# A change to a kernel

A Trainium2 kernel in Tile. Each change is traced through the code before it is run; then its result is given, and at the end why.

## The inputs

From the reference program:

~~~python
kernel_name = 'mk_decoder_postln_d2_seqx_r4_c6a919'
~~~

The reference program's inputs, by name, type and shape:

~~~text
x: float32 [32, 100, 256]
ctx_1024: float32 [32, 361, 256]
mask_BxSxS2_ff1: float32 [32, 100, 361]
mask_BxS2_ff1: float32 [32, 361]
L0_attn_w_qkv: float32 [768, 256]
L0_attn_w_conv1: float32 [256]
L0_xattn_W_k: float32 [256, 256]
L0_xattn_b_k: float32 [256]
L0_xattn_W_o: float32 [256, 256]
L0_xattn_b_o: float32 [256]
L0_ffn_Wg: float32 [256, 1]
L0_ffn_Wq: float32 [256, 256]
L0_ffn_Wk: float32 [256, 256]
L0_ffn_Wv: float32 [256, 256]
L0_ffn_Wo: float32 [256, 256]
L1_attn_Wq: float32 [256, 256]
L1_attn_bq: float32 [256]
L1_attn_Wk: float32 [256, 256]
L1_attn_bk: float32 [256]
L1_attn_Wv: float32 [256, 256]
L1_attn_bv: float32 [256]
L1_attn_Wo: float32 [256, 256]
L1_attn_bo: float32 [256]
L1_xattn_Wq: float32 [256, 256]
L1_xattn_bq: float32 [256]
L1_xattn_Wk: float32 [256, 256]
L1_xattn_bk: float32 [256]
L1_xattn_Wv: float32 [256, 256]
L1_xattn_bv: float32 [256]
L1_xattn_Wo: float32 [256, 256]
L1_xattn_bo: float32 [256]
L1_ffn_w_int8: int32 [256, 256]
L1_ffn_weight_scale: float32 []
L1_ffn_bias: float32 [256]
~~~

## The kernel

This version passes the check below. Parts that the changes do not touch are left out, as marked.

~~~python
import math
from contextlib import ExitStack
import concourse.bass as bass
import concourse.tile as tile
from concourse import mybir
from concourse.masks import make_identity
from concourse._compat import with_exitstack
F32 = mybir.dt.float32
I32 = mybir.dt.int32
AF = mybir.ActivationFunctionType
ALU = mybir.AluOpType
AX = mybir.AxisListType
# ... lines 13 to 18 stand in the diff
TOPK = S // 2
SLOT = 64
HALF_BAND = 64
KC = [(0, 128), (128, 128), (256, 105)]
EPS_LN = 1e-5
# ... lines 24 to 29 left out
def decoder_kernel(ctx: ExitStack, tc: tile.TileContext, a: dict, out: bass.AP):
    nc = tc.nc
    const = ctx.enter_context(tc.tile_pool(name="const", bufs=1))
    wp = ctx.enter_context(tc.tile_pool(name="weights", bufs=1))
    small = ctx.enter_context(tc.tile_pool(name="small", bufs=3))
    mm = ctx.enter_context(tc.tile_pool(name="mm", bufs=4, space=bass.MemoryType.PSUM))
    scp = ctx.enter_context(tc.tile_pool(name="scp", bufs=2, space=bass.MemoryType.PSUM))
    def bank(name):
        return mm.tile([P, 512], F32, tag="mm", name=name)
    ident = const.tile([P, P], F32, name="ident")
    make_identity(nc, ident)
    mhalf = const.tile([P, G], F32, name="mhalf")
    nc.gpsimd.memset(mhalf, -0.5)
    ones = const.tile([P, S], F32, name="ones")
    nc.gpsimd.memset(ones, 1.0)
    band = const.tile([S, S], F32, name="band")
    nc.gpsimd.memset(band, 0.0)
    for sign in (1, -1):
        nc.gpsimd.affine_select(
            out=band, in_=band, compare_op=ALU.is_ge, fill=NEG, base=HALF_BAND,
            pattern=[[sign, S]], channel_multiplier=-sign,
# ... lines 51 to 53 left out
    nc.gpsimd.affine_select(
        out=lower, in_=lower, compare_op=ALU.is_gt, fill=0.0, base=0,
        pattern=[[-1, S]], channel_multiplier=1,
    )
    slot_i = const.tile([S, TOPK], I32, name="slot_i")
    nc.gpsimd.iota(slot_i, pattern=[[1, TOPK]], base=0, channel_multiplier=0)
    slots = const.tile([S, SLOT], F32, name="slots")
    nc.gpsimd.memset(slots, -1.0)
    nc.vector.tensor_copy(slots[:, :TOPK], slot_i)
    blk = const.tile([P, 8, DH], F32, name="blk")
    nc.gpsimd.memset(blk, 1.0)
    nc.gpsimd.affine_select(
        out=blk, in_=blk, compare_op=ALU.is_ge, fill=0.0, base=0,
        pattern=[[-DH, 8], [0, DH]], channel_multiplier=1,
    )
    nc.gpsimd.affine_select(
        out=blk, in_=blk, compare_op=ALU.is_ge, fill=0.0, base=DH - 1,
        pattern=[[DH, 8], [0, DH]], channel_multiplier=-1,
    )
    par = const.tile([P, 2], F32, name="par")
    nc.vector.tensor_reduce(
        par, blk[:, :, 0:1].rearrange("p (q j) o -> p j (q o)", j=2), AX.X, ALU.add
    )
    halves = const.tile([2 * TOPK, 2], F32, name="halves")
    nc.gpsimd.memset(halves, 1.0)
    nc.gpsimd.affine_select(
        out=halves[:, 0:1], in_=halves[:, 0:1], compare_op=ALU.is_ge, fill=0.0, base=TOPK - 1,
        pattern=[[0, 1]], channel_multiplier=-1,
    )
    nc.gpsimd.affine_select(
        out=halves[:, 1:2], in_=halves[:, 1:2], compare_op=ALU.is_ge, fill=0.0, base=-TOPK,
        pattern=[[0, 1]], channel_multiplier=1,
    )
# ... lines 87 to 95 stand in the diff
        nc.scalar.dma_start(t, a[name])
        return t
    def load_row(pool, name):
        t = pool.tile([S, D], F32, name="r_" + name)
        nc.scalar.dma_start(t, a[name].partition_broadcast(S))
# ... lines 101 to 131 stand in the diff
            e = pa.tile([B, n], F32, name="e_" + name)
            s = pa.tile([B, 1], F32, name="s_" + name)
            nc.scalar.activation(e, src, AF.Exp, bias=nm, accum_out=s)
            r = pa.tile([B, 1], F32, name="rs_" + name)
# ... lines 136 to 198 stand in the diff
        pav = bank("pav")
# ... lines 200 to 231 stand in the diff
    bo0 = load_row(wp, "L0_xattn_b_o")
    wgf = load_row(wp, "L0_ffn_Wg")
    wqf = load_w(wp, "wqf", a["L0_ffn_Wq"])
    wkf = load_w(wp, "wkf", a["L0_ffn_Wk"])
    wvf = load_w(wp, "wvf", a["L0_ffn_Wv"])
    wof = load_w(wp, "wof", a["L0_ffn_Wo"])
    wqa = load_w(wp, "wqa", a["L1_attn_WqT"])
    wka = load_w(wp, "wka", a["L1_attn_WkT"])
    wva = load_w(wp, "wva", a["L1_attn_WvT"])
    woa = load_w(wp, "woa", a["L1_attn_WoT"])
    bqa = load_col(wp, "L1_attn_bq")
    bka = load_col(wp, "L1_attn_bk")
    bva = load_row(wp, "L1_attn_bv")
    boa = load_row(wp, "L1_attn_bo")
    b_ffn = load_row(wp, "L1_ffn_bias")
    lseq = wp.tile([B, S2], F32, name="lseq")
    with tc.tile_pool(name="pw", bufs=1) as pw:
        sm = pw.tile([B, S2], F32, name="sm")
        nc.sync.dma_start(sm, a["mask_BxS2_ff1"])
        smc = pw.tile([B, S2], F32, name="smc")
        nc.vector.tensor_scalar_max(smc, sm, LN_MIN)
        nc.scalar.activation(smc, smc, AF.Ln)
        nc.vector.tensor_scalar(sm, sm, 0.0, NEG, ALU.is_equal, ALU.mult)
        nc.vector.tensor_add(lseq, sm, smc)
        wqT = load_w(pw, "wqT1", a["L1_xattn_WqT"])
        wkT1 = load_w(pw, "wkT1", a["L1_xattn_WkT"])
        wvT1 = load_w(pw, "wvT1", a["L1_xattn_WvT"])
        wo1 = load_w(pw, "wo1", a["L1_xattn_Wo"])
# ... lines 260 to 263 left out
        def product(lhs, rhs, name):
            t = wp.tile([P, 2, D], F32, name=name)
            pp = bank("p" + name)
# ... lines 267 to 272 left out
        def product_col(lhs, col, name):
            t = wp.tile([P, 2], F32, name=name)
            pp = bank("p" + name)
            for m in range(2):
                for k in range(2):
                    nc.tensor.matmul(pp[:, m : m + 1], lhs[:, k, chunk(m)], col[:, k : k + 1],
                                     start=(k == 0), stop=(k == 1))
            nc.vector.tensor_copy(t, pp[:, 0:2])
            return t
        wqk1 = product(wqT, wkT1, "wqk1")
        wvo1 = product(wvT1, wo1, "wvo1")
        bqk1 = product_col(wkT1, bq1, "bqk1")
        wqb1 = product_col(wqT, bk1, "wqb1")
        def spread_col(col, name):
            t = pw.tile([P, 2, S], F32, name=name)
            for k in range(2):
                nc.vector.tensor_scalar_mul(t[:, k, :], ones, col[:, k : k + 1])
# ... lines 290 to 294 left out
        bqbk = wp.tile([S, 1], F32, name="bqbk")
        nc.vector.tensor_copy(bqbk, pbb[:S, 0:1])
# ... lines 297 to 300 left out
        bvo1 = wp.tile([S, D], F32, name="bvo1")
        nc.vector.tensor_tensor(bvo1, pbo[:S, :D], bo1, ALU.add)
        wi = pw.tile([P, 2, D], I32, name="wi")
        nc.scalar.dma_start(wi, a["L1_ffn_wT"].rearrange("(k p) o -> p k o", p=P))
        ws = pw.tile([P, 1], F32, name="ws")
# ... lines 306 to 325 stand in the diff
            for b in range(G):
                nc.tensor.transpose(pt[:, k * GS + b * S : k * GS + (b + 1) * S], x[:, b, chunk(k)], ident[:S, :S])
        t = wk.tile([P, 2, GS], F32, tag="xT", name="xT_" + name)
        nc.scalar.copy(t.rearrange("p k n -> p (k n)"), pt[:, : 2 * GS])
        return t
    def plus_bias(x, bias, name):
        t = wk.tile([S, G, D], F32, tag="xb", name="xb_" + name)
        for b in range(G):
            nc.gpsimd.tensor_tensor(t[:, b, :], x[:, b, :], bias, ALU.add)
        return t
    def new_y(name):
        return wk.tile([S, G, D], F32, tag="y", name="y_" + name)
    def cross_attention(g, xT, w_qk, b_qk, row_vec, row_const, logs, scale, w_out, name):
        s = state[g]
        pq = bank("pq_" + name)
        for m in range(2):
            for k in range(2):
                nc.tensor.matmul(pq[:, m * GS : (m + 1) * GS], w_qk[:, k, chunk(m)], xT[:, k, :],
                                 start=(k == 0), stop=(k == 1))
        qk = wk.tile([P, 2, GS], F32, tag="qk", name="qk_" + name)
        if b_qk is None:
            nc.scalar.copy(qk.rearrange("p k n -> p (k n)"), pq[:, : 2 * GS])
        else:
            for m in range(2):
                nc.scalar.activation(qk[:, m, :], pq[:, m * GS : (m + 1) * GS], AF.Identity, bias=b_qk[:, m : m + 1])
        prb = bank("prb_" + name)
        for b in range(G):
            for k in range(2):
                nc.tensor.matmul(prb[:S, b : b + 1], xT[:, k, b * S : (b + 1) * S], row_vec[:, k : k + 1],
                                 start=(k == 0), stop=(k == 1))
        rb = small.tile([S, G], F32, tag="rb", name="rb_" + name)
        if row_const is None:
            nc.vector.tensor_copy(rb, prb[:S, 0:G])
        else:
            nc.vector.tensor_scalar_add(rb, prb[:S, 0:G], row_const)
# ... lines 361 to 367 stand in the diff
            sc = ps[:S, :S2]
            for k in range(2):
                nc.tensor.matmul(sc, qk[:, k, b * S : (b + 1) * S], ctxT[:, k, :],
                                 start=(k == 0), stop=(k == 1 and logs is None))
            e = wk.tile([S, S2], F32, tag="e", name=f"e_{name}_{b}")
            if logs is not None:
                bb = g * G + b
                nc.tensor.matmul(sc, ident[:B, bb : bb + 1].to_broadcast([B, S]), lseq, start=False, stop=True)
                nc.vector.scalar_tensor_tensor(e, sc, rb[:, b : b + 1], logs[:, b, :], ALU.add, ALU.add)
                nc.vector.tensor_reduce(mx[:, b : b + 1], e, AX.X, ALU.max)
            else:
# ... lines 379 to 396 stand in the diff
        for b in range(G):
# ... lines 398 to 403 stand in the diff
            nc.vector.scalar_tensor_tensor(y[:, b, :], pf[:S, b * D : (b + 1) * D], rinv[:, b : b + 1], xb[:, b, :],
                                           ALU.mult, ALU.add)
    def layer0_cross(g):
        s = state[g]
        x = s["x"]
        s["ctxT"] = []
        for b in range(G):
            t = cxp.tile([P, 2, S2], F32, tag="ctxT", name=f"ctxT{g}_{b}")
            for k in range(2):
                pt = bank(f"pc{g}_{b}_{k}")
# ... lines 414 to 419 stand in the diff
        nc.vector.tensor_scalar_max(logs, cm, LN_MIN)
# ... lines 421 to 432 stand in the diff
                nc.scalar.activation(dst[:, :, j, :], src, AF.Copy, scale=par[:, j : j + 1])
            else:
                for m in range(2):
                    nc.vector.tensor_scalar(dst[:, m, j, :], src[:, m, :], bias[:, m : m + 1], par[:, j : j + 1],
                                            ALU.add, ALU.mult)
    def layer0_routed(g):
        s = state[g]
        x = s["x"]
        lg = small.tile([S, G], F32, tag="lg", name=f"lg{g}")
        rank = small.tile([S, G, 2], F32, tag="rank", name=f"rank{g}")
        junk = wk.tile([S, D], F32, tag="junk", bufs=1, name=f"junk{g}")
        wide = wk.tile([S, G, S], F32, tag="wide", bufs=1, name=f"wide{g}")
        pl = bank(f"plg{g}")
        for b in range(G):
# ... lines 447 to 452 stand in the diff
                                    accum_out=rank[:, b, 0:1])
            nc.vector.scalar_tensor_tensor(junk[:, S : 2 * S], row, lg[:, b : b + 1], lower, ALU.is_equal, ALU.mult,
                                           accum_out=rank[:, b, 1:2])
        rk = small.tile([S, G], F32, tag="rk", name=f"rk{g}")
        nc.vector.tensor_reduce(rk, rank, AX.X, ALU.add)
        gate = small.tile([S, G], F32, tag="gate", name=f"gate{g}")
# ... lines 459 to 464 stand in the diff
        psel = bank(f"psel{g}")
# ... lines 466 to 500 stand in the diff
                pv[: 2 * TOPK, b * D : (b + 1) * D].rearrange("p (q j e) -> p q j e", q=8, j=2),
# ... lines 502 to 508 stand in the diff
                r = slice(32 * (2 * h + ii), 32 * (2 * h + ii) + 32)
                for m in range(2):
                    for b in range(G):
                        nc.tensor.matmul(
                            sc[b * SLOT : (b + 1) * SLOT, ii, m * 2 * TOPK : (m + 1) * 2 * TOPK],
                            q[r, m, b * SLOT : (b + 1) * SLOT],
                            kk[r, m, :, b * SLOT : b * SLOT + TOPK], start=True, stop=True,
                        )
            sv = sc[:, :, : 4 * TOPK].rearrange("p i (q n) -> p i q n", n=TOPK)
            mx = small.tile([P, 8], F32, tag="fmx", name=f"fmx{g}_{h}")
            nc.vector.tensor_reduce(mx.rearrange("p (i q) -> p i q", i=2), sv, AX.X, ALU.max)
            e = wk.tile([P, 8, TOPK], F32, tag="fe", name=f"fe{g}_{h}")
            nc.vector.tensor_tensor(
                e.rearrange("p (i q) n -> p i q n", i=2), sv,
# ... lines 523 to 556 stand in the diff
                nc.tensor.matmul(pf[:S, b * D : (b + 1) * D], oT[:, b, m * S : (m + 1) * S], wof[:, m, :],
                                 start=(m == 0), stop=(m == 1))
# ... lines 559 to 569 stand in the diff
            for m in range(2):
# ... lines 571 to 596 stand in the diff
                    r = slice(32 * (2 * h + ii), 32 * (2 * h + ii) + 32)
                    for m in range(2):
                        nc.tensor.matmul(sc[:S, ii, m * GS : (m + 1) * GS], q[r, m, b * S : (b + 1) * S],
                                         kk[r, m, :, b * S : (b + 1) * S], start=True, stop=True)
                e = wk.tile([S, 8, S], F32, tag="ae", name=f"ae{g}_{b}_{h}")
                nc.vector.tensor_tensor(
                    e.rearrange("p (i q) n -> p i q n", i=2),
                    sc[:S, :, : 4 * S].rearrange("p i (q n) -> p i q n", n=S),
                    band.unsqueeze(1).unsqueeze(1).to_broadcast([S, 2, 4, S]), ALU.add,
                )
                mx = small.tile([S, 8], F32, tag="amx", name=f"amx{g}_{b}_{h}")
# ... lines 608 to 629 stand in the diff
                nc.tensor.matmul(pf[:S, b * D : (b + 1) * D], oT[:, k, b * S : (b + 1) * S], woa[:, k, :],
                                 start=(k == 0), stop=(k == 1))
# ... lines 632 to 646 stand in the diff
        xb = plus_bias(x, b_ffn, f"q{g}")
        ss = small.tile([S, G], F32, tag="ss", name=f"ss{g}")
        xn = wk.tile([S, G, D], F32, tag="xn", bufs=1, name=f"xn{g}")
        for b in range(G):
            nc.scalar.activation(xn[:, b, :], x[:, b, :], AF.Square, accum_out=ss[:, b : b + 1])
        nc.vector.tensor_scalar(ss, ss, 1.0 / D, EPS_RMS, ALU.mult, ALU.add)
        rs = small.tile([S, G], F32, tag="rms", name=f"rms{g}")
# ... lines 654 to 659 stand in the diff
        qs = small.tile([S, G], F32, tag="qs", name=f"qs{g}")
        nc.vector.reciprocal(qs, am)
        nc.vector.tensor_scalar_mul(qs, qs, 127.0)
        qi = small.tile([S, G], F32, tag="qi", name=f"qi{g}")
        nc.vector.reciprocal(qi, qs)
        for b in range(G):
            nc.vector.tensor_scalar(xn[:, b, :], xn[:, b, :], qs[:, b : b + 1], ROUND, ALU.mult, ALU.add)
# ... lines 667 to 673 stand in the diff
                nc.tensor.matmul(pf[:S, b * D : (b + 1) * D], xT[:, k, b * S : (b + 1) * S], wdq[:, k, :],
                                 start=(k == 0), stop=(k == 1))
        y = new_y(f"q{g}")
# ... lines 677 to 692 stand in the diff
    import concourse.bacc as _bacc
    import concourse.tile as _tile
    from concourse import mybir as _mybir
    from concourse.bass_utils import run_bass_kernel_spmd as _run
    i = {k: _np.asarray(v) for k, v in inputs.items()}
    given = {n: i[n] for n in (
        "x", "ctx_1024", "mask_BxSxS2_ff1", "mask_BxS2_ff1", "L0_attn_w_qkv", "L0_xattn_W_k",
# ... lines 700 to 724 left out
~~~

## The check

Each version is built for the chip and then run in the instruction-level simulator with its race detector on. The run must end, and the outputs must be finite and agree with the reference within bounds. A version can fail by a data race, a semaphore race, a deadlock, NaN or inf, wrong values, a read of memory that it has not written, or a refusal by the build. The simulator fills memory that was never written with NaN and refuses most reads of bytes that still belong to an earlier tile. Tile gives a tile its slot at its first write; tiles of one tag take their slots in the order in which the code first writes them, while other ready work may be reordered; a deadlock over slots is found when the kernel is built.

## Change 1, to the kernel above

~~~diff
--- before.py
+++ after.py
@@ -13,6 +13,7 @@
 B, S, S2, D = 32, 100, 361, 256
 P = 128
 H, DH = 16, 16
+E1 = DH + 1
 G = 2
 NG = B // G
 GS = G * S
@@ -87,9 +88,24 @@
     x_all = const.tile([S, B, D], F32, name="x_all")
     for i in range(0, B, 8):
         nc.sync.dma_start(x_all[:, i : i + 8, :], a["x"][i : i + 8].rearrange("b n d -> n b d"))
-    def load_w(pool, name, src, eng=None):
+    cxp = ctx.enter_context(tc.tile_pool(name="cxp", bufs=4 * G))
+    state: dict = {}
+    def load_group(g):
+        s = state[g] = {"ctx": [], "x": x_all[:, g * G : (g + 1) * G, :]}
+        for b in range(G):
+            bb = g * G + b
+            c = cxp.tile([P, 3, D], F32, tag="ctx", name=f"ctx{bb}")
+            nc.sync.dma_start(c[:, 0:2, :], a["ctx_1024"][bb, 0 : 2 * P].rearrange("(c p) d -> p c d", p=P))
+            nc.sync.dma_start(c[: KC[2][1], 2, :], a["ctx_1024"][bb, 2 * P : S2])
+            s["ctx"].append(c)
+        m = cxp.tile([S, G, S2], F32, tag="cm", bufs=2, name=f"cm{g}")
+        nc.sync.dma_start(m, a["mask_BxSxS2_ff1"][g * G : (g + 1) * G].rearrange("b n k -> n b k"))
+        s["cm"] = m
+    load_group(0)
+    load_group(1)
+    def load_w(pool, name, src):
         t = pool.tile([P, 2, D], F32, name=name)
-        (eng or nc.scalar).dma_start(t, src.rearrange("(k p) o -> p k o", p=P))
+        nc.scalar.dma_start(t, src.rearrange("(k p) o -> p k o", p=P))
         return t
     def load_col(pool, name):
         t = pool.tile([P, 2], F32, name="c_" + name)
@@ -101,31 +117,41 @@
         return t
     def chunk(m):
         return slice(m * P, (m + 1) * P)
+    agent_tok = wp.tile([B, S], F32, name="agent_tok")
+    agent_v = wp.tile([B, D], F32, name="agent_v")
     with tc.tile_pool(name="pa", bufs=1) as pa:
         wq = load_w(pa, "wq0", a["L0_attn_w_qkv"][0:D])
         w1 = load_col(pa, "L0_attn_w_conv1")
         wkT = load_w(pa, "wkT0", a["L0_attn_wkT"])
         wv = load_w(pa, "wv0", a["L0_attn_w_qkv"][2 * D : 3 * D])
         wvT = load_w(pa, "wvT0", a["L0_attn_wvT"])
+        eye = pa.tile([P, B, B], F32, name="eye")
+        nc.gpsimd.memset(eye, 1.0)
+        nc.gpsimd.affine_select(out=eye, in_=eye, compare_op=ALU.is_equal, fill=0.0, base=0,
+                                pattern=[[1, B], [-1, B]], channel_multiplier=0)
+        w1s = pa.tile([P, 2, S], F32, name="w1s")
+        for k in range(2):
+            nc.vector.tensor_scalar_mul(w1s[:, k, :], ones, w1[:, k : k + 1])
         pu = bank("pu")
-        for m in range(2):
-            for k in range(2):
-                nc.tensor.matmul(pu[:, m : m + 1], wq[:, k, chunk(m)], w1[:, k : k + 1],
-                                 start=(k == 0), stop=(k == 1))
-        u = pa.tile([P, 2], F32, name="u")
-        nc.vector.tensor_copy(u, pu[:, 0:2])
-        xT = pa.tile([P, 2, B * S], F32, name="xT_all")
-        for i in range(0, B, 4):
-            for k in range(2):
-                pt = bank(f"pxT{i}_{k}")
-                for j in range(4):
-                    nc.tensor.transpose(pt[:, j * S : (j + 1) * S], x_all[:, i + j, chunk(k)], ident[:S, :S])
-                if k == 0:
-                    nc.vector.tensor_copy(xT[:, k, i * S : (i + 4) * S], pt[:, : 4 * S])
-                else:
-                    nc.scalar.copy(xT[:, k, i * S : (i + 4) * S], pt[:, : 4 * S])
-        def tok(k, b):
-            return xT[:, k, b * S : (b + 1) * S]
+        for k in range(2):
+            nc.tensor.matmul(pu[:S, :D], w1s[:, k, :], wq[:, k, :], start=(k == 0), stop=(k == 1))
+        u = pa.tile([S, D], F32, name="u")
+        nc.scalar.copy(u, pu[:S, :D])
+        agent = pa.tile([S, B], F32, name="agent")
+        for b in range(B):
+            junk = pa.tile([S, D], F32, tag="junk", bufs=2, name=f"ja{b}")
+            nc.vector.scalar_tensor_tensor(junk, x_all[:, b, :], 1.0, u, ALU.mult, ALU.mult,
+                                           accum_out=agent[:, b : b + 1])
+        agent_s = pa.tile([S, B], F32, name="agent_s")
+        nc.vector.tensor_scalar_mul(agent_s, agent, D ** -0.5)
+        pgt = bank("pgt")
+        nc.tensor.transpose(pgt[:B, :S], agent, ident[:S, :S])
+        ag = pa.tile([B, S], F32, name="ag")
+        nc.vector.tensor_copy(ag, pgt[:B, :S])
+        nc.vector.tensor_sub(ag, ag, ag)
+        nc.scalar.activation(agent_tok, ag, AF.Exp)
+        nc.vector.reciprocal(ag, agent_tok)
+        nc.vector.tensor_mul(agent_tok, agent_tok, ag)
         def softmax_rows(src, n, name):
             nm = pa.tile([B, 1], F32, name="nm_" + name)
             nc.vector.tensor_reduce(nm, src, AX.X, ALU.max, negate=True)
@@ -136,63 +162,43 @@
             nc.vector.reciprocal(r, s)
             nc.vector.tensor_scalar_mul(e, e, r)
             return e
-        pg = bank("pg")
-        for b in range(B):
-            for k in range(2):
-                nc.tensor.matmul(pg[:S, b : b + 1], tok(k, b), u[:, k : k + 1],
-                                 start=(k == 0), stop=(k == 1))
-        agent = pa.tile([S, B], F32, name="agent")
-        nc.vector.tensor_copy(agent, pg[:S, :B])
-        agent_s = pa.tile([S, B], F32, name="agent_s")
-        nc.vector.tensor_scalar_mul(agent_s, agent, D ** -0.5)
-        pgt = bank("pgt")
-        nc.tensor.transpose(pgt[:B, :S], agent, ident[:S, :S])
-        ag = pa.tile([B, S], F32, name="ag")
-        nc.vector.tensor_copy(ag, pgt[:B, :S])
-        nc.vector.tensor_sub(ag, ag, ag)
-        agt = pa.tile([B, S], F32, name="agt")
-        nc.scalar.activation(agt, ag, AF.Exp)
-        agr = pa.tile([B, S], F32, name="agr")
-        nc.vector.reciprocal(agr, agt)
-        nc.vector.tensor_mul(agt, agt, agr)
-        spread = pa.tile([B, B, S], F32, name="spread")
-        nc.vector.tensor_tensor(
-            spread, agt.unsqueeze(1).to_broadcast([B, B, S]),
-            ident[:B, :B].unsqueeze(2).to_broadcast([B, B, S]), ALU.mult,
-        )
+        def columns(rows, name):
+            pt = bank("pt_" + name)
+            for k in range(2):
+                nc.tensor.transpose(pt[:, k * B : (k + 1) * B], rows[:, chunk(k)], ident[:B, :B])
+            c = pa.tile([P, 2, B], F32, name="c_" + name)
+            nc.vector.tensor_copy(c.rearrange("p k b -> p (k b)"), pt[:, : 2 * B])
+            return c
+        def project(rows, w, dst, name):
+            c = columns(rows, name)
+            pp = bank("pp_" + name)
+            for k in range(2):
+                nc.tensor.matmul(pp[:B, :D], c[:, k, :], w[:, k, :], start=(k == 0), stop=(k == 1))
+            if dst is None:
+                return pp[:B, :D]
+            nc.vector.tensor_copy(dst, pp[:B, :D])
+            return dst
         def token_sums(w, name):
+            wd = pa.tile([S, B, B], F32, tag="wd", name="wd_" + name)
+            nc.vector.tensor_tensor(wd, eye[:S], w.unsqueeze(2).to_broadcast([S, B, B]), ALU.mult)
             py = bank("p" + name)
             for b in range(B):
-                for m in range(2):
-                    nc.tensor.matmul(py[:, m * B + b : m * B + b + 1], x_all[:, b, chunk(m)], w[:, b : b + 1],
-                                     start=True, stop=True)
-            y = pa.tile([P, 2, B], F32, name=name)
-            nc.vector.tensor_copy(y.rearrange("p k b -> p (k b)"), py[:, : 2 * B])
+                nc.tensor.matmul(py[:B, :D], wd[:, b, :], x_all[:, b, :], start=(b == 0), stop=(b == B - 1))
+            y = pa.tile([B, D], F32, name=name)
+            nc.vector.tensor_copy(y, py[:B, :D])
             return y
-        yT = token_sums(agent_s, "yT")
-        pl = bank("pl")
-        for k in range(2):
-            nc.tensor.matmul(pl[:B, :D], yT[:, k, :], wkT[:, k, :], start=(k == 0), stop=(k == 1))
-        attn = softmax_rows(pl[:B, :D], D, "attn")
-        pat = bank("pat")
-        for k in range(2):
-            nc.tensor.transpose(pat[:, k * B : (k + 1) * B], attn[:, chunk(k)], ident[:B, :B])
-        attnT = pa.tile([P, 2, B], F32, name="attnT")
-        nc.vector.tensor_copy(attnT.rearrange("p k b -> p (k b)"), pat[:, : 2 * B])
-        ptt = bank("ptt")
-        for m in range(2):
-            for k in range(2):
-                nc.tensor.matmul(ptt[:, m * B : (m + 1) * B], wv[:, k, chunk(m)], attnT[:, k, :],
-                                 start=(k == 0), stop=(k == 1))
-        tT = pa.tile([P, 2, B], F32, name="tT")
-        nc.vector.tensor_copy(tT.rearrange("p k b -> p (k b)"), ptt[:, : 2 * B])
-        pvl = bank("pvl")
-        for b in range(B):
-            for k in range(2):
-                nc.tensor.matmul(pvl[:S, b : b + 1], tok(k, b), tT[:, k, b : b + 1],
-                                 start=(k == 0), stop=(k == 1))
+        attn = softmax_rows(project(token_sums(agent_s, "ya"), wkT, None, "lk"), D, "attn")
+        tv = project(attn, wv, pa.tile([B, D], F32, name="tv"), "tv")
         vl = pa.tile([S, B], F32, name="vl")
-        nc.vector.tensor_copy(vl, pvl[:S, :B])
+        for b0 in range(0, B, 2):
+            pb = bank(f"ptv{b0}")
+            for b in (b0, b0 + 1):
+                nc.tensor.matmul(pb[:S, (b - b0) * D : (b - b0 + 1) * D], ident[:B, b : b + 1].to_broadcast([B, S]), tv,
+                                 start=True, stop=True)
+            for b in (b0, b0 + 1):
+                junk = pa.tile([S, D], F32, tag="junk", bufs=2, name=f"jv{b}")
+                nc.vector.scalar_tensor_tensor(junk, pb[:S, (b - b0) * D : (b - b0 + 1) * D], 1.0, x_all[:, b, :],
+                                               ALU.mult, ALU.mult, accum_out=vl[:, b : b + 1])
         pvt = bank("pvt")
         nc.tensor.transpose(pvt[:B, :S], vl, ident[:S, :S])
         av = softmax_rows(pvt[:B, :S], S, "av")
@@ -200,32 +206,7 @@
         nc.tensor.transpose(pav[:S, :B], av, ident[:B, :B])
         avT = pa.tile([S, B], F32, name="avT")
         nc.vector.tensor_copy(avT, pav[:S, :B])
-        rT = token_sums(avT, "rT")
-        pov = bank("pov")
-        for k in range(2):
-            nc.tensor.matmul(pov[:B, :D], rT[:, k, :], wvT[:, k, :], start=(k == 0), stop=(k == 1))
-        ov = pa.tile([B, D], F32, name="ov")
-        nc.vector.tensor_copy(ov, pov[:B, :D])
-        def layernorm(y, dst):
-            st = small.tile([S, G, 6], F32, tag="st", name="st")
-            mv = small.tile([S, G, 2], F32, tag="mv", name="mv")
-            for b in range(G):
-                nc.vector.bn_stats(st[:, b, :], y[:, b, :])
-                nc.vector.bn_aggr(mv[:, b, :], st[:, b, :])
-            ve = small.tile([S, G], F32, tag="ve", name="ve")
-            nc.vector.tensor_scalar_add(ve, mv[:, :, 1], EPS_LN)
-            rs = small.tile([S, G], F32, tag="rs", name="rs")
-            nc.gpsimd.tensor_tensor(rs, ve, mhalf[:S, :], ALU.pow)
-            for b in range(G):
-                nc.vector.tensor_scalar(dst[:, b, :], y[:, b, :], mv[:, b, 0:1], rs[:, b : b + 1],
-                                        ALU.subtract, ALU.mult)
-        for g in range(NG):
-            pr = bank(f"pr{g}")
-            for b in range(G):
-                nc.tensor.matmul(pr[:S, b * D : (b + 1) * D], spread[:, g * G + b, :], ov, start=True, stop=True)
-            xg = x_all[:, g * G : (g + 1) * G, :]
-            nc.vector.tensor_tensor(xg, pr[:S, :].rearrange("p (b d) -> p b d", b=G), xg, ALU.add)
-            layernorm(xg, xg)
+        project(token_sums(avT, "ra"), wvT, agent_v, "agv")
     wk0 = load_w(wp, "wk0", a["L0_xattn_W_k"])
     bk0 = load_col(wp, "L0_xattn_b_k")
     wo0 = load_w(wp, "wo0", a["L0_xattn_WoT"])
@@ -306,20 +287,33 @@
         nc.scalar.dma_start(ws, a["L1_ffn_weight_scale"].partition_broadcast(P))
         wdq = wp.tile([P, 2, D], F32, name="wdq")
         nc.vector.tensor_scalar_mul(wdq, wi, ws)
-    cxp = ctx.enter_context(tc.tile_pool(name="cxp", bufs=4 * G))
     wk = ctx.enter_context(tc.tile_pool(name="work", bufs=2))
-    state: dict = {}
-    def load_group(g):
-        s = state[g] = {"ctx": [], "x": x_all[:, g * G : (g + 1) * G, :]}
-        for b in range(G):
-            bb = g * G + b
-            c = cxp.tile([P, 3, D], F32, tag="ctx", name=f"ctx{bb}")
-            nc.sync.dma_start(c[:, 0:2, :], a["ctx_1024"][bb, 0 : 2 * P].rearrange("(c p) d -> p c d", p=P))
-            nc.sync.dma_start(c[: KC[2][1], 2, :], a["ctx_1024"][bb, 2 * P : S2])
-            s["ctx"].append(c)
-        m = wk.tile([S, G, S2], F32, tag="cm", name=f"cm{g}")
-        nc.sync.dma_start(m, a["mask_BxSxS2_ff1"][g * G : (g + 1) * G].rearrange("b n k -> n b k"))
-        s["cm"] = m
+    def layernorm(y, dst):
+        st = small.tile([S, G, 6], F32, tag="st", name="st")
+        mv = small.tile([S, G, 2], F32, tag="mv", name="mv")
+        for b in range(G):
+            nc.vector.bn_stats(st[:, b, :], y[:, b, :])
+            nc.vector.bn_aggr(mv[:, b, :], st[:, b, :])
+        ve = small.tile([S, G], F32, tag="ve", name="ve")
+        nc.vector.tensor_scalar_add(ve, mv[:, :, 1], EPS_LN)
+        rs = small.tile([S, G], F32, tag="rs", name="rs")
+        nc.gpsimd.tensor_tensor(rs, ve, mhalf[:S, :], ALU.pow)
+        for b in range(G):
+            nc.vector.tensor_scalar(dst[:, b, :], y[:, b, :], mv[:, b, 0:1], rs[:, b : b + 1],
+                                    ALU.subtract, ALU.mult)
+    def layer0_agent(g):
+        x = state[g]["x"]
+        spread = wk.tile([B, G, S], F32, tag="spread", bufs=1, name=f"spread{g}")
+        for b in range(G):
+            nc.vector.tensor_scalar_mul(spread[:, b, :], agent_tok, ident[:B, g * G + b : g * G + b + 1])
+        pr = bank(f"pr{g}")
+        for b in range(G):
+            nc.tensor.matmul(pr[:S, b * D : (b + 1) * D], spread[:, b, :], agent_v, start=True, stop=True)
+        yield
+        y = new_y(f"a{g}")
+        nc.vector.tensor_tensor(y, pr[:S, :].rearrange("p (b d) -> p b d", b=G), x, ALU.add)
+        layernorm(y, x)
+        yield
     def transposed(x, name):
         pt = bank("pt_" + name)
         for k in range(2):
@@ -361,7 +355,8 @@
         mx = small.tile([S, G], F32, tag="mx", name="mx_" + name)
         nm = small.tile([S, G], F32, tag="nm", name="nm_" + name)
         sums = small.tile([S, G], F32, tag="sums", name="sums_" + name)
-        po = bank("po_" + name)
+        oT = wk.tile([P, G, 2, S], F32, tag="oT", bufs=1, name="oT_" + name)
+        yield
         for b in range(G):
             ctxT = s["ctxT"][b]
             ps = bank(f"ps_{name}_{b}")
@@ -379,18 +374,21 @@
                 nc.vector.tensor_scalar(e, sc, rb[:, b : b + 1], None, ALU.add, ALU.max, accum_out=mx[:, b : b + 1])
             nc.vector.tensor_scalar_mul(nm[:, b : b + 1], mx[:, b : b + 1], -scale)
             nc.scalar.activation(e, e, AF.Exp, bias=nm[:, b : b + 1], scale=scale, accum_out=sums[:, b : b + 1])
+            yield
             pt = bank(f"pe_{name}_{b}")
             for i, (k0, n) in enumerate(KC):
                 nc.tensor.transpose(pt[:n, i * S : (i + 1) * S], e[:, k0 : k0 + n], ident[:S, :S])
             eT = wk.tile([P, 3, S], F32, tag="eT", name=f"eT_{name}_{b}")
             nc.vector.tensor_copy(eT[:, 0:2, :], pt[:, 0 : 2 * S].rearrange("p (c n) -> p c n", c=2))
             nc.vector.tensor_copy(eT[: KC[2][1], 2, :], pt[: KC[2][1], 2 * S : 3 * S])
-            for m in range(2):
-                o = po[:, (b * 2 + m) * S : (b * 2 + m + 1) * S]
+            yield
+            po = bank(f"po_{name}_{b}")
+            for m in range(2):
+                o = po[:, m * S : (m + 1) * S]
                 for i, (k0, n) in enumerate(KC):
                     nc.tensor.matmul(o, s["ctx"][b][:n, i, chunk(m)], eT[:n, i, :], start=(i == 0), stop=(i == 2))
-        oT = wk.tile([P, G, 2, S], F32, tag="oT", bufs=1, name="oT_" + name)
-        nc.scalar.copy(oT.rearrange("p b m n -> p (b m n)"), po[:, : 2 * GS])
+            nc.scalar.copy(oT[:, b, :, :].rearrange("p m n -> p (m n)"), po[:, : 2 * S])
+            yield
         rinv = small.tile([S, G], F32, tag="rinv", name="rinv_" + name)
         nc.vector.reciprocal(rinv, sums)
         pf = bank("pf_" + name)
@@ -398,6 +396,7 @@
             for m in range(2):
                 nc.tensor.matmul(pf[:S, b * D : (b + 1) * D], oT[:, b, m, :], w_out[:, m, :],
                                  start=(m == 0), stop=(m == 1))
+        yield
         return pf, rinv
     def residual(pf, rinv, xb, y):
         for b in range(G):
@@ -414,6 +413,7 @@
                 for i, (k0, n) in enumerate(KC):
                     nc.tensor.transpose(pt[:, k0 : k0 + n], s["ctx"][b][:n, i, chunk(k)], ident[:n, :n])
                 nc.scalar.copy(t[:, k, :], pt[:, :S2])
+                yield
             s["ctxT"].append(t)
         cm = s["cm"]
         logs = wk.tile([S, G, S2], F32, tag="logs", bufs=1, name=f"logs{g}")
@@ -421,12 +421,15 @@
         nc.scalar.activation(logs, logs, AF.Ln)
         nc.vector.tensor_scalar(cm, cm, 0.0, NEG, ALU.is_equal, ALU.mult)
         nc.gpsimd.tensor_tensor(logs, logs, cm, ALU.add)
+        yield
         xT = transposed(x, f"c{g}")
         xb = plus_bias(x, bo0, f"c{g}")
-        pf, rinv = cross_attention(g, xT, wk0, None, bk0, None, logs, 1.0, wo0, f"c{g}")
+        yield
+        pf, rinv = yield from cross_attention(g, xT, wk0, None, bk0, None, logs, 1.0, wo0, f"c{g}")
         y = new_y(f"c{g}")
         residual(pf, rinv, xb, y)
         layernorm(y, x)
+        yield
     def split_heads(src, dst, bias, n):
         for j in range(2):
             if bias is None:
@@ -447,6 +450,7 @@
             nc.vector.scalar_tensor_tensor(junk, x[:, b, :], 1.0, wgf, ALU.mult, ALU.mult, accum_out=lg[:, b : b + 1])
             nc.gpsimd.tensor_scalar_mul(wide[:, b, :], ones[:S, :], lg[:, b : b + 1])
             nc.tensor.transpose(pl[:S, b * S : (b + 1) * S], wide[:, b, :], ident[:S, :S])
+        yield
         for b in range(G):
             row = pl[:S, b * S : (b + 1) * S]
             nc.vector.tensor_scalar(junk[:, :S], row, lg[:, b : b + 1], None, ALU.is_gt, ALU.add,
@@ -459,6 +463,7 @@
         nc.scalar.activation(gate, lg, AF.Exp, scale=-1.0)
         nc.vector.tensor_scalar_add(gate, gate, 1.0)
         nc.vector.reciprocal(gate, gate)
+        yield
         selT = wk.tile([S, G, SLOT], F32, tag="selT", bufs=1, name=f"selT{g}")
         for b in range(G):
             nc.vector.tensor_scalar(selT[:, b, :], slots, rk[:, b : b + 1], None, ALU.is_equal)
@@ -466,35 +471,38 @@
         nc.tensor.transpose(psel[:, :S], selT.rearrange("p b r -> p (b r)"), ident[:S, :S])
         sel = wk.tile([P, S], F32, tag="sel", bufs=1, name=f"sel{g}")
         nc.vector.tensor_copy(sel, psel[:, :S])
+        yield
         NS = G * SLOT
         px = bank(f"pxs{g}")
         for k in range(2):
             for b in range(G):
                 nc.tensor.matmul(px[:, k * NS + b * SLOT : k * NS + (b + 1) * SLOT], x[:, b, chunk(k)], selT[:, b, :],
                                  start=True, stop=True)
-        xs = wk.tile([P, 2, NS], F32, tag="xs", name=f"xs{g}")
+        xs = wk.tile([P, 2, NS], F32, tag="xs", bufs=1, name=f"xs{g}")
         nc.scalar.copy(xs.rearrange("p k n -> p (k n)"), px[:, : 2 * NS])
-        xd = wk.tile([P, 2 * G, 2, TOPK], F32, tag="xd", name=f"xd{g}")
+        xd = wk.tile([P, 2 * G, 2, TOPK], F32, tag="xd", bufs=1, name=f"xd{g}")
         kept = xs.rearrange("p k (b r) -> p (k b) r", r=SLOT)[:, :, :TOPK]
         for j in range(2):
             nc.gpsimd.tensor_copy(xd[:, :, j, :], kept)
+        yield
         pqk = bank(f"pqk{g}")
         for i, w in enumerate((wqf, wkf)):
             for m in range(2):
                 for k in range(2):
                     nc.tensor.matmul(pqk[:, (2 * i + m) * NS : (2 * i + m + 1) * NS], w[:, k, chunk(m)], xs[:, k, :],
                                      start=(k == 0), stop=(k == 1))
-        q = wk.tile([P, 2, NS], F32, tag="fq", name=f"fq{g}")
+        q = wk.tile([P, 2, NS], F32, tag="fq", bufs=1, name=f"fq{g}")
         nc.vector.tensor_copy(q.rearrange("p m n -> p (m n)"), pqk[:, : 2 * NS])
-        kk = wk.tile([P, 2, 2, NS], F32, tag="fk", name=f"fk{g}")
+        kk = wk.tile([P, 2, 2, NS], F32, tag="fk", bufs=1, name=f"fk{g}")
         split_heads(pqk[:, 2 * NS : 4 * NS].rearrange("p (m n) -> p m n", m=2), kk, None, NS)
+        yield
         pv = bank(f"pvf{g}")
         for b in range(G):
             for k in range(2):
                 nc.tensor.matmul(pv[: 2 * TOPK, b * D : (b + 1) * D],
                                  xd[:, k * G + b, :, :].rearrange("p j r -> p (j r)"), wvf[:, k, :],
                                  start=(k == 0), stop=(k == 1))
-        v = wk.tile([2 * TOPK, G, 8, 2, DH + 1], F32, tag="fv", name=f"fv{g}")
+        v = wk.tile([2 * TOPK, G, 8, 2, DH + 1], F32, tag="fv", bufs=1, name=f"fv{g}")
         for b in range(G):
             nc.vector.tensor_tensor(
                 v[:, b, :, :, :DH],
@@ -502,7 +510,8 @@
                 halves.unsqueeze(1).unsqueeze(3).to_broadcast([2 * TOPK, 8, 2, DH]), ALU.mult,
             )
             nc.gpsimd.tensor_copy(v[:, b, :, :, DH], halves.unsqueeze(1).to_broadcast([2 * TOPK, 8, 2]))
-        pav = bank(f"pavf{g}")
+        yield
+        o = wk.tile([P, 2, 2, 4, DH], F32, tag="fo", bufs=1, name=f"fo{g}")
         for h in range(2):
             sc = scp.tile([P, 2, 512], F32, tag="sc", name=f"fs{g}_{h}")
             for ii in range(2):
@@ -523,34 +532,41 @@
                 mx.rearrange("p (i q) -> p i q", i=2).unsqueeze(3).to_broadcast([P, 2, 4, TOPK]), ALU.subtract,
             )
             nc.scalar.activation(e, e, AF.Exp, scale=DH ** -0.5)
+            yield
             pt = bank(f"pft{g}_{h}")
             for t in range(4):
                 nc.tensor.transpose(pt[: 2 * TOPK, t * P : (t + 1) * P],
                                     e[:, 2 * t : 2 * t + 2, :].rearrange("p j n -> p (j n)"), ident)
             eT = wk.tile([2 * TOPK, 4, P], F32, tag="feT", name=f"feT{g}_{h}")
             nc.scalar.copy(eT.rearrange("p t n -> p (t n)"), pt[: 2 * TOPK, :])
+            yield
+            pav = bank(f"pavf{g}_{h}")
             for ii in range(2):
                 for m in range(2):
-                    t, pair = 2 * ii + m, 4 * m + 2 * h + ii
+                    pair = 4 * m + 2 * h + ii
                     for b in range(G):
                         nc.tensor.matmul(
-                            pav[b * SLOT : (b + 1) * SLOT, pair * 2 * (DH + 1) : (pair + 1) * 2 * (DH + 1)],
-                            eT[:, t, b * SLOT : (b + 1) * SLOT],
+                            pav[b * SLOT : (b + 1) * SLOT, (2 * m + ii) * 2 * E1 : (2 * m + ii + 1) * 2 * E1],
+                            eT[:, 2 * ii + m, b * SLOT : (b + 1) * SLOT],
                             v[:, b, pair, :, :].rearrange("p j e -> p (j e)"), start=True, stop=True,
                         )
-        ov = pav[:, : H * (DH + 1)].rearrange("p (h e) -> p h e", h=H)
-        ri = small.tile([P, H], F32, tag="fri", name=f"fri{g}")
-        nc.vector.reciprocal(ri, ov[:, :, DH])
-        o = wk.tile([P, H, DH], F32, tag="fo", bufs=1, name=f"fo{g}")
-        nc.vector.tensor_tensor(o, ov[:, :, :DH], ri.unsqueeze(2).to_broadcast([P, H, DH]), ALU.mult)
+            ov = pav[:, : 8 * E1].rearrange("p (m q e) -> p m q e", m=2, q=4)
+            ri = small.tile([P, 8], F32, tag="fri", name=f"fri{g}_{h}")
+            nc.vector.reciprocal(ri.rearrange("p (m q) -> p m q", m=2), ov[:, :, :, DH])
+            nc.vector.tensor_tensor(
+                o[:, :, h, :, :], ov[:, :, :, :DH],
+                ri.rearrange("p (m q) -> p m q", m=2).unsqueeze(3).to_broadcast([P, 2, 4, DH]), ALU.mult,
+            )
+            yield
         pb = scp.tile([P, 2, 512], F32, tag="sc", name=f"pb{g}")
-        of = o.rearrange("p h e -> p (h e)")
+        of = o.rearrange("p m h q e -> p (m h q e)")
         for b in range(G):
             r = slice(b * SLOT, (b + 1) * SLOT)
             for m in range(2):
                 nc.tensor.matmul(pb[:, b, m * S : (m + 1) * S], of[r, chunk(m)], sel[r, :], start=True, stop=True)
         oT = wk.tile([P, G, 2 * S], F32, tag="foT", bufs=1, name=f"foT{g}")
         nc.scalar.copy(oT, pb[:, :, : 2 * S])
+        yield
         pf = bank(f"pff{g}")
         for b in range(G):
             for m in range(2):
@@ -559,11 +575,13 @@
         y = new_y(f"f{g}")
         residual(pf, gate, x, y)
         layernorm(y, x)
+        yield
     def layer1_self(g):
         s = state[g]
         x = s["x"]
         xT = transposed(x, f"s{g}")
         xb = plus_bias(x, boa, f"s{g}")
+        yield
         pq = bank(f"psq{g}")
         pk = bank(f"psk{g}")
         for w, pp in ((wqa, pq), (wka, pk)):
@@ -571,26 +589,28 @@
                 for k in range(2):
                     nc.tensor.matmul(pp[:, m * GS : (m + 1) * GS], w[:, k, chunk(m)], xT[:, k, :],
                                      start=(k == 0), stop=(k == 1))
-        q = wk.tile([P, 2, GS], F32, tag="aq", name=f"aq{g}")
+        q = wk.tile([P, 2, GS], F32, tag="aq", bufs=1, name=f"aq{g}")
         for m in range(2):
             nc.scalar.activation(q[:, m, :], pq[:, m * GS : (m + 1) * GS], AF.Identity, bias=bqa[:, m : m + 1])
-        kk = wk.tile([P, 2, 2, GS], F32, tag="ak", name=f"ak{g}")
+        kk = wk.tile([P, 2, 2, GS], F32, tag="ak", bufs=1, name=f"ak{g}")
         split_heads(pk[:, : 2 * GS].rearrange("p (m n) -> p m n", m=2), kk, bka, GS)
+        yield
         pv = bank(f"psv{g}")
         for b in range(G):
             for k in range(2):
                 nc.tensor.matmul(pv[:S, b * D : (b + 1) * D], xT[:, k, b * S : (b + 1) * S], wva[:, k, :],
                                  start=(k == 0), stop=(k == 1))
-        v = wk.tile([S, G, H, DH + 1], F32, tag="av", name=f"av{g}")
+        v = wk.tile([S, G, H, DH + 1], F32, tag="av", bufs=1, name=f"av{g}")
         nc.gpsimd.memset(v[:, :, :, DH : DH + 1], 1.0)
         for b in range(G):
             nc.vector.tensor_tensor(
                 v[:, b, :, :DH], pv[:S, b * D : (b + 1) * D].rearrange("p (h e) -> p h e", h=H),
                 bva.rearrange("p (h e) -> p h e", h=H), ALU.add,
             )
+        yield
         o = wk.tile([S, G, D], F32, tag="ao", bufs=1, name=f"ao{g}")
         for b in range(G):
-            pav = bank(f"pava{g}_{b}")
+            oh = o[:, b, :].rearrange("p (m h q e) -> p m h q e", m=2, h=2, q=4)
             for h in range(2):
                 sc = scp.tile([P, 2, 512], F32, tag="sc", name=f"as{g}_{b}_{h}")
                 for ii in range(2):
@@ -608,22 +628,34 @@
                 nc.vector.tensor_reduce(mx, e, AX.X, ALU.max)
                 nc.gpsimd.tensor_tensor(e, e, mx.unsqueeze(2).to_broadcast([S, 8, S]), ALU.subtract)
                 nc.scalar.activation(e, e, AF.Exp, scale=DH ** -0.5)
+                yield
+                eTs = []
                 for ii in range(2):
                     pt = bank(f"pat{g}_{b}_{h}_{ii}")
                     for t in range(4):
                         nc.tensor.transpose(pt[:S, t * S : (t + 1) * S], e[:, 4 * ii + t, :], ident[:S, :S])
-                    eT = wk.tile([S, 4, S], F32, tag="aeT", name=f"aeT{g}_{b}_{h}_{ii}")
+                    eT = wk.tile([S, 4, S], F32, tag="aeT", bufs=4, name=f"aeT{g}_{b}_{h}_{ii}")
                     nc.scalar.copy(eT.rearrange("p t n -> p (t n)"), pt[:S, : 4 * S])
-                    for t in range(4):
-                        head = 8 * (t // 2) + 2 * (2 * h + ii) + t % 2
-                        nc.tensor.matmul(pav[:S, head * (DH + 1) : (head + 1) * (DH + 1)], eT[:, t, :],
-                                         v[:, b, head, :], start=True, stop=True)
-            ov = pav[:S, : H * (DH + 1)].rearrange("p (h e) -> p h e", h=H)
-            ri = small.tile([S, H], F32, tag="ari", name=f"ari{g}_{b}")
-            nc.vector.reciprocal(ri, ov[:, :, DH])
-            nc.vector.tensor_tensor(o[:, b, :].rearrange("p (h e) -> p h e", h=H), ov[:, :, :DH],
-                                    ri.unsqueeze(2).to_broadcast([S, H, DH]), ALU.mult)
+                    eTs.append(eT)
+                    yield
+                pav = bank(f"pava{g}_{b}_{h}")
+                for ii in range(2):
+                    for m in range(2):
+                        for j in range(2):
+                            n = 4 * m + 2 * ii + j
+                            head = 8 * m + 4 * h + 2 * ii + j
+                            nc.tensor.matmul(pav[:S, n * E1 : (n + 1) * E1], eTs[ii][:, 2 * m + j, :],
+                                             v[:, b, head, :], start=True, stop=True)
+                ov = pav[:S, : 8 * E1].rearrange("p (m q e) -> p m q e", m=2, q=4)
+                ri = small.tile([S, 8], F32, tag="ari", name=f"ari{g}_{b}_{h}")
+                nc.vector.reciprocal(ri.rearrange("p (m q) -> p m q", m=2), ov[:, :, :, DH])
+                nc.vector.tensor_tensor(
+                    oh[:, :, h, :, :], ov[:, :, :, :DH],
+                    ri.rearrange("p (m q) -> p m q", m=2).unsqueeze(3).to_broadcast([S, 2, 4, DH]), ALU.mult,
+                )
+                yield
         oT = transposed(o, f"o{g}")
+        yield
         pf = bank(f"pfs{g}")
         for b in range(G):
             for k in range(2):
@@ -632,15 +664,18 @@
         y = new_y(f"s{g}")
         nc.vector.tensor_tensor(y, pf[:S, :].rearrange("p (b d) -> p b d", b=G), xb, ALU.add)
         layernorm(y, x)
+        yield
     def layer1_cross(g):
         s = state[g]
         x = s["x"]
         xT = transposed(x, f"d{g}")
         xb = plus_bias(x, bvo1, f"d{g}")
-        pf, rinv = cross_attention(g, xT, wqk1, bqk1, wqb1, bqbk, None, D ** -0.5, wvo1, f"d{g}")
+        yield
+        pf, rinv = yield from cross_attention(g, xT, wqk1, bqk1, wqb1, bqbk, None, D ** -0.5, wvo1, f"d{g}")
         y = new_y(f"d{g}")
         residual(pf, rinv, xb, y)
         layernorm(y, x)
+        yield
     def layer1_ffn(g):
         s = state.pop(g)
         x = s["x"]
@@ -654,6 +689,7 @@
         nc.gpsimd.tensor_tensor(rs, ss, mhalf[:S, :], ALU.pow)
         for b in range(G):
             nc.vector.tensor_scalar_mul(xn[:, b, :], x[:, b, :], rs[:, b : b + 1])
+        yield
         am = small.tile([S, G], F32, tag="am", name=f"am{g}")
         nc.vector.tensor_reduce(am, xn, AX.X, ALU.max, apply_absolute_value=True)
         nc.vector.tensor_scalar_max(am, am, EPS_ACT)
@@ -667,7 +703,9 @@
         nc.vector.tensor_scalar(xn, xn, ROUND, 127.0, ALU.subtract, ALU.min)
         for b in range(G):
             nc.vector.tensor_scalar(xn[:, b, :], xn[:, b, :], -128.0, qi[:, b : b + 1], ALU.max, ALU.mult)
+        yield
         xT = transposed(xn, f"q{g}")
+        yield
         pf = bank(f"pfq{g}")
         for b in range(G):
             for k in range(2):
@@ -677,16 +715,21 @@
         nc.vector.tensor_tensor(y, pf[:S, :].rearrange("p (b d) -> p b d", b=G), xb, ALU.add)
         z = wk.tile([S, G, D], F32, tag="z", bufs=1, name=f"z{g}")
         layernorm(y, z)
+        yield
         nc.gpsimd.dma_start(out[g * G : (g + 1) * G].rearrange("b n d -> n b d"), z)
-    stages = [layer0_cross, layer0_routed, layer1_self, layer1_cross, layer1_ffn]
-    lag = [0, 1, 2, 3, 3]
-    load_group(0)
-    for t in range(NG + lag[-1]):
-        if t + 1 < NG:
-            load_group(t + 1)
-        for n in sorted(range(len(stages)), key=lambda n: (-lag[n], n)):
-            if 0 <= t - lag[n] < NG:
-                stages[n](t - lag[n])
+    def in_turn(*parts):
+        def chain(g):
+            for part in parts:
+                yield from part(g)
+        return chain
+    done = object()
+    lanes = [in_turn(layer0_agent, layer0_cross), layer0_routed, layer1_self, in_turn(layer1_cross, layer1_ffn)]
+    for step in range(NG + len(lanes) - 1):
+        if 1 <= step < NG - 1:
+            load_group(step + 1)
+        running = [lane(step - n) for n, lane in enumerate(lanes) if 0 <= step - n < NG][::-1]
+        while running:
+            running = [r for r in running if next(r, done) is not done]
 _OUT = ((B, S, D), "float32")
 def kernel(**inputs):
     import numpy as _np
~~~

### Trace

1. The diff in order.
   - Hunk 1: `E1 = DH + 1`.
   - Hunk 2: pool `cxp` and `load_group` move up. `cm` goes to `cxp` with `bufs=2`. Groups 0 and 1 are loaded early.
   - Hunks 3 to 5: the agent block is rewritten. `eye`, `w1s`, `junk` and `wd` are new. It ends in `agent_tok` and `agent_v`, both in `wp`.
   - Hunk 6: `layernorm` moves, and `layer0_agent` adds tag `spread` and a tile of tag `y`.
   - Hunks on cross attention: yields are added, `po` becomes one bank per b, and `oT` is written in halves.
   - Hunks on routed and self: `bufs=1` on several tags, `aeT` with 4, `pav` per half, and yields.
   - Last hunks: `yield from`, and four lanes run round by round through `next`.

2. Agent block, first half. `w1s[:, k, :]` is [128, 100] and `wq[:, k, :]` is [128, 256]. Every row of `pu[:S, :D]` is therefore w1ᵀ·wq, the old `u` spread over partitions. `scalar_tensor_tensor` with `accum_out` sums x·u over D into column b, which is what `pg` held. `agent_tok` is exp(ag − ag) times its reciprocal, all ones, as before.

3. Agent block, second half. `eye` keeps 1 where i = j over free indices [B, B], so `wd[:, b, :]` has column b of `w` in column b only. Thirty-two matmuls with start at b=0 and stop at b=31 accumulate row b in `py[:B, :D]`. `columns` transposes [32, 128] pieces into [128, 32]. In the `ptv` loop, two column ranges of one bank each use start and stop. The second start clears bits but not data, which is harmless because the first group is complete. `agent_v` and `agent_tok` are written before `layer0_agent` reads them.

4. Head order. In routed, the pair 4m+2h+ii is stored at position 2m+ii of the half. `ov` is [P, 2, 4, 17], and `o[:, :, h, :, :]` puts it at (m, h, q), which is head 8m+4h+q. Self uses n = 4m+2ii+j and head 8m+4h+2ii+j, the same mapping. `eTs[ii][:, 2m+j, :]` matches the old t = 2m+j. Each half uses 8·17 = 136 columns of one bank, and all of them are written.

5. PSUM space: `mm` has 4 banks and `scp` has 2·2, eight in all, unchanged. SBUF growth is small: `cm` changes pools, `spread` adds 800 B, `aeT` adds 2·1600 B, and several tags fall to one slot.

6. `load_group` in the steps. `ctx` has 8 slots and each group takes 2. Group 4 is requested at the top of step 3, while groups 0 to 3 hold all 8. Group 0's are last read in that same step's `layer1_cross(0)`. Does that block anything in step 3? Only the loads for group 4 wait, and no lane reads group 4 before step 4. `ctxT` for group 3 takes slots 7 and 8. `cm` for group 2 waits only for step 0. These close.

7. The lanes share tags of `wk`, whose default is `bufs=2`. Tag `xb` is taken by `plus_bias` in `layer0_cross`, `layer1_self`, `layer1_cross` and `layer1_ffn`, and is now held across yields. Tag `y` is taken by every stage. Can the interleaving make them wait on each other? Step 3 is the first with all four lanes: lane 3 on g=0, lane 2 on g=1, lane 1 on g=2, lane 0 on g=3. `[::-1]` runs them in the order 3, 2, 1, 0 within a round.

8. Rounds of lane 3, one per `next`.
   - Round 1: `xb_d0`.
   - Round 2: cross attention setup.
   - Rounds 3 to 5: b=0. Rounds 6 to 8: b=1.
   - Round 9: `pf`. Round 10: `y_d0`, the last read of `xb_d0`.
   - Round 11: `layer1_ffn` begins with `xb_q0`. Round 12: quantise. Round 13: transpose.
   - Round 14: `y_q0`, written by `nc.vector.tensor_tensor(y, pf..., xb, ALU.add)`.

9. Rounds of lane 2.
   - Round 1: `xb_s1`. Rounds 2 and 3: q, k, v.
   - Each (b, h) yields after exp, after two transposes and after the division, so four rounds: rounds 4 to 19.
   - Round 20: transpose. Round 21: `y_s1`, the last read of `xb_s1`.

10. Rounds of lane 0.
    - Rounds 1 and 2: agent, with `y_a3` in round 2.
    - Rounds 3 to 6: four `ctxT` yields. Round 7: logs. Round 8: `xb_c3`.
    - Round 9: setup. Rounds 10 to 15: both b. Round 16: `pf`.
    - Round 17: `y_c3` in `residual`, the last read of `xb_c3`.
    
    Lane 1 uses no `xb`. Its `y_f2` comes in round 14.

11. `xb` order in step 3: d0 (1), s1 (1), c3 (8), q0 (11), with two slots. d0 and s1 fill both. c3 takes d0's slot once `y_d0` is made. d0 needs nothing from c3, so that wait ends. q0 then needs the slot of s1 or of c3.

12. What frees those? `xb_c3` is freed by the instructions that write `y_c3`, and `xb_s1` by the one that writes `y_s1`. `y` order is a3 (2), d0 (10), q0 (14), f2 (14), c3 (17), s1 (21). Tiles of one tag are first written in code order, so `y_c3` and `y_s1` come after the first write of `y_q0`. That write reads `xb_q0`, which has no slot.

13. Can reordering of ready work break this? The cycle is `xb_q0` → release of `xb_c3` or `xb_s1` → `y_c3` or `y_s1` → first write of `y_q0` → `xb_q0`. Every link is a data dependency, slot occupancy, or first-write order within a tag. A free `y` slot does not help, because the order of `y` first writes puts q0 ahead. The old driver ran each stage whole, so only one `xb` was needed at a time.

14. Steps 0 to 2 never run lane 3, so at most s and c are live and no such cycle exists there. The cycle first closes in step 3, and it is found when the kernel is built.

15. The arithmetic and index changes hold up where traced. The one fault is the slot cycle between tags `xb` and `y`, which holds on every schedule and precedes any run. The forecast is a deadlock reported at build.

Verdict before the run: it deadlocks (chance of passing: 5 in 100).

### Result

The version deadlocked.

~~~text
DeadlockException: Deadlock detected!
Tile spread5_2936 (needed by I-2937, InstTensorScalarPtr from kernel.py::308) is waiting for a slot of tag 'spread' of pool 'work' (bufs=1); all of that tag's slots are held by spread4_2267.
Tile ctx10_2228 (needed by I-2229, InstDMACopy from kernel.py::98) is waiting for a slot of tag 'ctx' of pool 'cxp' (bufs=8); all of that tag's slots are held by ctx2_121, ctx3_124, ctx4_729, ctx5_732, ctx6_1038, ctx7_1041, ctx8_1559, ctx9_1562.
Tile xb_q0_1956 (needed by I-1957, InstTensorTensor from kernel.py::328) is waiting for a slot of tag 'xb' of pool 'work' (bufs=2); all of that tag's slots are held by xb_c3_1864, xb_s1_1584.
Tile logs5_3164 (needed by I-3165, InstTensorScalarPtr from kernel.py::420) is waiting for a slot of tag 'logs' of pool 'work' (bufs=1); all of that tag's slots are held by logs4_2495.
Tile cm7_3572 (needed by I-3573, InstDMACopy from kernel.py::102) is waiting for a slot of tag 'cm' of pool 'cxp' (bufs=2); all of that tag's slots are held by cm5_2234, cm6_2903.
Tile av3_3015 (needed by I-3016, InstMemset from kernel.py::604) is waiting for a slot of tag 'av' of pool 'work' (bufs=1); all of that tag's slots are held by av2_2346.
If the tiles on a line above must be live at the same time, raise bufs= for their tag or give some of them another tag.
  line 764, in kernel: with _tile.TileContext(nc) as tc:
~~~

## Trying a fix

Steps 11 to 13 found it: `xb_q0_1956`, I-1957, waits on tag `xb` (bufs=2), held by `xb_c3_1864` and `xb_s1_1584`. The other five lines belong to later groups queued behind it. A third slot is needed: s and c are live when q is written.

~~~diff
--- before.py
+++ after.py
@@ -324,5 +324,5 @@
         return t
     def plus_bias(x, bias, name):
-        t = wk.tile([S, G, D], F32, tag="xb", name="xb_" + name)
+        t = wk.tile([S, G, D], F32, tag="xb", bufs=3, name="xb_" + name)
         for b in range(G):
             nc.gpsimd.tensor_tensor(t[:, b, :], x[:, b, :], bias, ALU.add)
~~~

With three slots c3 takes the third and q0 takes d0's, freed by `y_d0`, which no longer waits on a later tile. No moment needs four. Banks peak at four in round 2: `pl`, `pr`, `pq`, `pk`. The slot adds 2048 B per partition to a rough 200,000 B, under about 208 KiB. Late `ctx` loads close no cycle. Left are unseen lines and the new summation order, which could move a rank or a rounding. Chance of passing: 86 in 100.

The patched version passed the check.

The run confirms that a third `xb` slot cures the fault; the patched version was not run on a chip. The words "no longer waits on a later tile" are wrong: `y_d0` waited on no later tile before the patch either, and the slot of `xb_d0` was freed in the failing version too. What changes is that `xb_c3` does not take that slot, so `xb_q0` can. All four lanes, their yields and the other slot counts stay, and the price is 2048 B per partition. The rough 200,000 B rests partly on left-out lines, and the run shows only that the space sufficed. Tag `xT` is likewise held across yields, but two are live at most, so its two slots suffice.

## Why change 1 failed

The deciding rule is Tile's: tiles of one tag are first written in the order in which the code writes them. A free slot of tag `y` therefore cannot let a later stage's write overtake the FFN's, and the release of an `xb` slot can hang on a write whose own input still needs one.

In the kernel before change 1 each stage was issued whole. In code order the last read of every `xb` came before the first write of the next, so two slots sufficed.

On a chip. The build stops while the instructions are being ordered, so no program exists and nothing reaches a chip.

The trace in hindsight. Steps 11 and 12 decided it: both orders of first writes recount correctly, and so do rounds 10, 14, 17 and 21. Step 6 treats the `ctx` loads as harmless; the line for `ctx10`, of group 5 and behind the stalled group 1, does not contradict that, and the patched version passed with those loads unchanged. The head mapping and sums of steps 2 to 4 were carried unchanged into the patched version, which passed. Step 5 lists SBUF growth without a total; the pass shows that it fits, with one more `xb` slot.

To carry over. When whole stages are turned into interleaved generators over shared pool tags, list each tag's first writes in the new issue order. For each tile that finds its tag's slots full, check that at least one holder can be released without a later tile of a second tag that is queued behind the waiting tile's own consumer.
